# A change to a kernel

A Trainium2 kernel in raw Bass. Each change is traced through the code before it is run; then its result is given, and at the end why.

## The inputs

From the reference program:

~~~python
kernel_name = 'mk_decoder_preln_d1_seqx_r4_3567b8'
~~~

The reference program's inputs, by name, type and shape:

~~~text
x: float32 [64, 256, 256]
ctx_1024: float32 [64, 120, 256]
L0_attn_W: float32 [768, 256]
L0_attn_b: float32 [768]
L0_xattn_Wq: float32 [256, 256]
L0_xattn_Wkv: float32 [32, 256]
L0_xattn_Wc: float32 [256, 256]
L0_ffn_W_router: float32 [256, 4]
L0_ffn_W1: float32 [4, 256, 1024]
L0_ffn_b1: float32 [4, 1024]
L0_ffn_Wo: float32 [1024, 256]
L0_ffn_bo: float32 [256]
L0_ffn_ln_gamma: float32 [256]
L0_ffn_ln_beta: float32 [256]
~~~

## The kernel

This version passes the check below. Parts that the changes do not touch are left out, as marked.

~~~python
from contextlib import ExitStack
import concourse.bass as bass
from concourse import mybir
from concourse.alu_op_type import AluOpType as ALU
F32 = mybir.dt.float32
F32R = mybir.dt.float32r
BF16 = mybir.dt.bfloat16
U32 = mybir.dt.uint32
I32 = mybir.dt.int32
ACT = mybir.ActivationFunctionType
AX_X = mybir.AxisListType.X
P = 128
C = 256
KC = C // P
T = 256
NT = T // P
H = 16
D = C // H
HP = H // KC
M = 120
E = 4
I = 1024
NTERM = 6
KR = NTERM * D
# ... lines 25 to 29 left out
TS = TILE // P
MI = I // P
ROW = C + 1
# ... lines 33 to 41 left out
        self.sem = sem
        self.per_sequence = per_sequence
    def value(self, b, k=None):
        return b * self.per_sequence + (self.per_sequence if k is None else k)
def begun(b):
    return not isinstance(b, int) or b >= 0
def decoder_kernel(nc, x, ctxT, wqkvT, bqkT, bv, wqT, wkvT, wcT, w_router, w1, b1T, wo, bo, gamma, beta, consts, out):
    B = x.shape[0]
    assert B % 2 == 0 and B >= 8
    with ExitStack() as stack:
        def sb(name, shape, dt=F32):
            return stack.enter_context(nc.sbuf_tensor(name, shape, dt))
        def signal(name, per_sequence, step=1):
            return Signal(stack.enter_context(nc.semaphore(name)), per_sequence * step)
        def dma_signal(name, per_sequence):
            return [Signal(stack.enter_context(nc.semaphore(f"{name}{par}")), 16 * per_sequence) for par in range(2)]
        def semaphore(name):
            return stack.enter_context(nc.semaphore(name))
        psum = stack.enter_context(nc.psum_tensor("psum", [P, 8, 512], F32))
        S_BANKS, ST_BANKS, Y_BANKS, MISC_BANKS = (0, 1), (2, 3), (4, 5), (6, 7)
        ROOM = B * T + TILE
        rows_dram = nc.dram_tensor("rows_dram", (E * ROOM + TILE, ROW), F32).ap()
# ... lines 64 to 75 left out
        ident = consts_sb[:, 0:P]
# ... lines 77 to 79 left out
        bqk_sb = sb("bqk_sb", [P, 2 * KC])
        bv_sb = sb("bv_sb", [P, C])
        wq_sb = sb("wq_sb", [P, KC, C])
        wmk_sb = sb("wmk_sb", [P, KC, KR])
        wmv_sb = sb("wmv_sb", [P, KC, D])
        wc_sb = sb("wc_sb", [P, KC, C])
# ... lines 86 to 92 left out
        padding = sb("padding", [P, TS, ROW])
# ... lines 94 to 119 left out
        KP = during_attention("KP", [P, 2, H, T], BF16)
        V = during_attention("V", [P, 2, NT, H, 2 * D])
# ... lines 122 to 124 left out
        PA = during_attention("PA", [P, H, T])
        PB = during_attention("PB", [P, H, P])
# ... lines 127 to 130 left out
        cz = during_attention("cz", [P, NT, C])
# ... lines 132 to 138 left out
        QC = during_attention("QC", [P, 2, H, T], BF16)
# ... lines 140 to 147 left out
        cv = during_attention("cv", [P, 2, D])
        VC = during_attention("VC", [P, 2, 2 * D])
# ... lines 150 to 162 left out
        x2 = during_attention("x2", [P, 2, NT, ROW])
        rz = during_attention("rz", [P, NT, C])
# ... lines 165 to 167 left out
        rrstd = during_attention("rrstd", [P, NT])
        wr_sb = during_attention("wr_sb", [P, KC, E])
        before_bf = during_attention("before_bf", [P, P], BF16)
        prefer = consts_sb[:, 3 * P + M + 3:3 * P + M + 3 + E]
        greatest = during_attention("greatest", [P, NT])
        equal = during_attention("equal", [P, NT, E])
        chosen = during_attention("chosen", [P, NT, E])
        chosen_bf = during_attention("chosen_bf", [P, NT, E], BF16)
        place = during_attention("place", [P, NT, E])
        row_no = during_attention("row_no", [P, NT])
        row_u = during_attention("row_u", [P, 2, NT], U32)
        w1_in = during_attention("w1_in", [P, 2, W1_COLS])
# ... lines 180 to 185 stand in the diff
        w1_high = sb("w1_high", [P, 2, KC, I], F32R)
        w1_low = sb("w1_low", [P, 2, KC, I], F32R)
        wo_high = sb("wo_high", [P, MI, C], F32R)
        wo_low = sb("wo_low", [P, MI, C], F32R)
        fzT_high = sb("fzT_high", [P, KC, TILE], F32R)
        fzT_low = sb("fzT_low", [P, KC, TILE], F32R)
        hT_high = sb("hT_high", [P, MI, TILE], F32R)
        hT_low = sb("hT_low", [P, MI, TILE], F32R)
        fz = sb("fz", [P, TS, C])
        zb = sb("zb", [P, 2, TS, C])
        xb = sb("xb", [P, 2, TS, C])
        ysum = sb("ysum", [P, TS, C])
        final = sb("final", [P, 2, TS, C])
        fx = sb("fx", [P, 2, TS, ROW])
# ... lines 200 to 208 left out
        plan_step = semaphore("plan_step")
        padding_made = semaphore("padding_made")
        padded = semaphore("padded")
# ... lines 212 to 230 left out
        wo_split = semaphore("wo_split")
# ... lines 232 to 236 left out
        rzT_made = signal("rzT_made", 1)
        rzT_copied = signal("rzT_copied", 1)
        logits_made = signal("logits_made", 1)
        rank_made = signal("rank_made", 1)
        ln3_step = signal("ln3_step", 3 * NT)
        ln3_rstd = signal("ln3_rstd", 2)
        route_step = signal("route_step", 6)
        number_made = signal("number_made", 1)
        place_step = signal("place_step", 5)
        consts_in = semaphore("consts_in")
        consts_ready = semaphore("consts_ready")
# ... lines 248 to 256 stand in the diff
        x_loaded = dma_signal("x_loaded", 1)
        xres_loaded = dma_signal("xres_loaded", 1)
        ctx_loaded = dma_signal("ctx_loaded", KC)
        q_packed = dma_signal("q_packed", NTERM)
        k_packed = dma_signal("k_packed", NTERM)
        mx_packed = dma_signal("mx_packed", 2)
        cq_packed = dma_signal("cq_packed", NTERM)
        cmx_packed = dma_signal("cmx_packed", 2)
        xT_made = signal("xT_made", 1)
        q_made = signal("q_made", 1)
        k_made = signal("k_made", 1)
# ... lines 268 to 325 left out
        ln1_rstd = signal("ln1_rstd", 2)
        ln2_rstd = signal("ln2_rstd", 2)
        q_low = signal("q_low", 1)
# ... lines 329 to 331 left out
        passed_sp = semaphore("passed_sp")
        passed_pool = semaphore("passed_pool")
        passed_dve = semaphore("passed_dve")
        passed_act = semaphore("passed_act")
        def steps(eng, body):
            for i in range(-1, B + LAGS):
                body(i, i % 2)
        def runs(i, lag):
            return not isinstance(i, int) or 0 <= i - lag < B
        def tile_steps(eng, body):
            for k in range(4):
                body(k, k % 2)
            end = TILES - 1 - (TILES - 1) % 2
            with eng.Fori(4, end, 2) as k:
                body(k, 0)
                body(k + 1, 1)
            for k in range(end, TILES + 2):
                body(k, k % 2)
# ... lines 350 to 376 stand in the diff
                    sp.sem_inc(passed_sp, 1)
                sp.dma_start(x_in[:, par], x[bass.ds(b % B, 1)].rearrange("o (t p) c -> p (o t) c", p=P)).then_inc(x_loaded[par].sem, 16)
            def pack(b, par, terms, part, parts, ready, packed, dst, reader):
                sp.wait_ge(ready.sem, ready.value(b))
                sp.sem_inc(passed_sp, 1)
                if part == 0 and begun(b - 2):
                    sp.wait_ge(reader.sem, reader.value(b - 2))
                    sp.sem_inc(passed_sp, 1)
                for t in range(NTERM):
                    if terms[t] == part:
                        sp.dma_start(dst[D * t:D * t + D, par].rearrange("d h n -> d (h n)"), parts[:, part, :]).then_inc(packed[par].sem, 16)
            def load_residual(b, par):
# ... lines 389 to 392 left out
            def load_ctx(b, par):
# ... lines 394 to 396 left out
                for c in range(KC):
                    sp.dma_start(ctx_sb[:, par, c, :], by_dim(ctxT[bass.ds(b, 1)].rearrange("o r m -> (o r) m"), c)).then_inc(ctx_loaded[par].sem, 16)
# ... lines 399 to 405 left out
            def send_self_max(b, par):
# ... lines 407 to 410 left out
                for part in range(2):
                    sp.dma_start(QP[KR + part:KR + part + 1, par], mxT[H * part:H * part + H, :]).then_inc(mx_packed[par].sem, 16)
            def send_cross_max(b, par):
                sp.wait_ge(cmxT_copied.sem, cmxT_copied.value(b))
                sp.sem_inc(passed_sp, 1)
                for part in range(2):
                    sp.dma_start(QC[KR + 1 + part:KR + 2 + part, par], cmxT[H * part:H * part + H, :]).then_inc(cmx_packed[par].sem, 16)
# ... lines 418 to 427 left out
            def body(i, par):
                if runs(i, 0):
                    pack(i, par, K_PARTS, 0, k_parts, k_high, k_packed, KP, st_made)
                if runs(i, 1):
                    send_self_max(i - 1, 1 - par)
                if runs(i, -2) and begun(i):
                    load_x(i + 2, par)
                if runs(i, 0):
                    pack(i, par, K_PARTS, 1, k_parts, k_mid, k_packed, KP, st_made)
                    pack(i, par, K_PARTS, 2, k_parts, k_low, k_packed, KP, st_made)
# ... lines 438 to 441 left out
                    load_ctx(i - 1, 1 - par)
                    store_w1_piece(i - 1, 1 - par)
                if runs(i, 0):
                    load_w1_piece(i, par)
                if runs(i, 2):
                    pack(i - 2, par, Q_PARTS, 0, cq_parts, cq_high, cq_packed, QC, cst_made)
                if runs(i, 3):
                    send_cross_max(i - 3, 1 - par)
                if runs(i, 2):
                    pack(i - 2, par, Q_PARTS, 1, cq_parts, cq_mid, cq_packed, QC, cst_made)
                    pack(i - 2, par, Q_PARTS, 2, cq_parts, cq_low, cq_packed, QC, cst_made)
                if runs(i, -1):
# ... lines 454 to 467 stand in the diff
            sp.wait_ge(place_step.sem, place_step.value(B - 1))
            sp.wait_ge(kc_step.sem, kc_step.value(B - 1))
            sp.wait_ge(ln3_rstd.sem, ln3_rstd.value(B - 1))
            for par in range(2):
                sp.wait_ge(x_loaded[par].sem, x_loaded[par].value(B // 2 - 1))
                sp.wait_ge(rows_sent[par].sem, rows_sent[par].value(B // 2 - 1))
            for par in range(2):
                sp.wait_ge(w1_piece_out[par].sem, w1_piece_out[par].value(B // 2 - 1))
            sp.wait_ge(plan_step, PLAN_STEPS)
            sp.wait_ge(padding_made, 2)
            for e in range(E):
                start = sp.value_load(next_u[0:1, e:e + 1], min_val=e * ROOM, max_val=e * ROOM + B * T)
                sp.dma_start(rows_dram[bass.ds(start, TILE)].rearrange("(p j) c -> p (j c)", p=P), padding[:].rearrange("p j c -> p (j c)")).then_inc(padded, 16)
            sp.dma_start(rows_dram[E * ROOM:E * ROOM + TILE].rearrange("(p j) c -> p (j c)", p=P), padding[:].rearrange("p j c -> p (j c)")).then_inc(padded, 16)
# ... lines 482 to 508 left out
        def _(pe):
            def latest(*readers):
                for sig, b, k in readers:
                    if not isinstance(b, int) or 0 <= b < B:
                        return sig.sem, sig.value(b, k)
                return consts_ready, VECTOR_CONSTS
            def transpose(dst, src, identity):
                return pe.transpose(dst, src, identity)
            def project(bank, lhs, rhs, width, m):
                for kc in range(KC):
                    last = pe.matmul(psum[:, bank, m * width:(m + 1) * width], lhs(kc, m), rhs(kc), start=(kc == 0), stop=(kc == KC - 1))
                return last
            def turn_z(b, bank, src, ready, made):
                pe.wait_ge(ready.sem, ready.value(b))
                for c in range(KC):
                    for t in range(NT):
                        last = transpose(psum[:, bank, c * T + t * P:c * T + (t + 1) * P], src[:, t, c * P:(c + 1) * P], ident)
                last.then_inc(made.sem, 1)
            def project_q(b, m):
                if m == 0:
                    pe.wait_ge(zT_copied.sem, zT_copied.value(b))
                last = project(7, lambda kc, m: wqk_sb[:, kc, m * P:(m + 1) * P], lambda kc: zT[:, kc, :], T, m)
                if m == KC - 1:
                    last.then_inc(q_made.sem, 1)
            def project_k(b, m):
                if m == 0:
                    pe.wait_ge(q_rest_made.sem, q_rest_made.value(b))
                last = project(7, lambda kc, m: wqk_sb[:, kc, C + m * P:C + (m + 1) * P], lambda kc: zT[:, kc, :], T, m)
                if m == KC - 1:
                    last.then_inc(k_made.sem, 1)
            def project_v(i):
                pe.wait_ge(*latest((place_step, i - 5, 5), (czT_copied, i - 3, 1)))
                for t in range(NT):
                    last = project(6, lambda kc, m: zT[:, kc, m * P:(m + 1) * P], lambda kc: wv_sb[:, kc, :], C, t)
                last.then_inc(v_made.sem, 1)
            def self_for_max(i, q, n):
# ... lines 545 to 552 left out
                if n < 4:
                    for j in range(4):
                        h = 4 * n + j
                        pe.matmul(psum[:, bank, j * P:(j + 1) * P], QP[0:KR, q, h, 0:P], KP[0:KR, q, h, 0:P], start=(j == 0), stop=False, skip_group_check=True)
                    diagonal = psum[:, bank, :]
                    masks = 4
                else:
                    for j in range(2):
                        h = 2 * (n - 4) + j
                        pe.matmul(psum[:, bank, j * T:(j + 1) * T], QP[0:KR, q, h, P:T], KP[0:KR, q, h, :], start=(j == 0), stop=False, skip_group_check=True)
                    diagonal = psum[:, bank, :].rearrange("p (j k) -> p j k", j=2)[:, :, P:T]
                    masks = 2
                pe.matmul(diagonal, ident_bf[:], mask_s[:].unsqueeze(1).broadcast_to([P, masks, P]), start=False, stop=True, skip_group_check=True).then_inc(s_made.sem, 1)
# ... lines 566 to 570 left out
            def self_scores(i, par, n):
                b, q = i - 1, 1 - par
                KS = KR + 2
# ... lines 574 to 581 left out
                if r < 2:
                    for j in range(2):
                        h = 4 * g + 2 * r + j
                        pe.matmul(psum[:, bank, j * T:(j + 1) * T], KP[0:KS, q, h, 0:P], QP[0:KS, q, h, :], start=(j == 0), stop=False, skip_group_check=True)
                    diagonal = psum[:, bank, :].rearrange("p (j k) -> p j k", j=2)[:, :, 0:P]
                    masks = 2
                else:
                    for j in range(4):
                        h = 4 * g + j
                        pe.matmul(psum[:, bank, j * P:(j + 1) * P], KP[0:KS, q, h, P:T], QP[0:KS, q, h, P:T], start=(j == 0), stop=False, skip_group_check=True)
                    diagonal = psum[:, bank, :]
                    masks = 4
                pe.matmul(diagonal, ident_bf[:], mask_t[:].unsqueeze(1).broadcast_to([P, masks, P]), start=False, stop=True, skip_group_check=True).then_inc(st_made.sem, 1)
# ... lines 595 to 609 left out
            def turn_y(b, n, copied, made, src, bank):
                pe.wait_ge(copied.sem, copied.value(b, n + 1))
                for t in range(NT):
                    for j in range(2):
                        last = transpose(psum[:, bank, (2 * t + j) * P:(2 * t + j + 1) * P], src[:, 2 * n + j, t * P:(t + 1) * P], ident)
                last.then_inc(made.sem, 1)
            def project_ctx(i, q):
# ... lines 617 to 619 left out
                for kc in range(KC):
                    pe.matmul(psum[0:KR, 4, 0:M], wmk_sb[:, kc, :], ctx_sb[:, q, kc, :], start=(kc == 0), stop=(kc == KC - 1))
                for kc in range(KC):
                    last = pe.matmul(psum[0:M, 4, P:P + D], ctx_sb[:, q, kc, :], wmv_sb[:, kc, :], start=(kc == 0), stop=(kc == KC - 1))
                last.then_inc(ckv_made.sem, 1)
            def project_cq(i, m):
# ... lines 626 to 628 left out
                last = project(4, lambda kc, m: wq_sb[:, kc, m * P:(m + 1) * P], lambda kc: czT[:, kc, :], T, m)
                if m == KC - 1:
                    last.then_inc(cq_made.sem, 1)
            def match(i, par):
                pe.wait_ge(*latest((cyT_copied, i - 4, 2), (mxT_copied, i - 1, 1), (y_scaled, i - 2, 2)))
                pe.wait_ge(cq_copied.sem, cq_copied.value(i - 2))
                for t in range(NT):
                    last = project(5, lambda kc, m: cqT[:, kc * T + m * P:kc * T + (m + 1) * P], lambda kc: ctx_sb[:, par, kc, :], M, t)
# ... lines 637 to 646 left out
            def cross_for_max(i, q, n):
                b = i - 3
                KS = KR + 1
# ... lines 650 to 659 left out
                for j in range(4):
                    last = pe.matmul(psum[:, bank, j * M:(j + 1) * M], QC[0:KS, q, 4 * g + j, t * P:(t + 1) * P], KCx[0:KS, q, 0:M], start=True, stop=True)
                last.then_inc(cs_made.sem, 1)
            def cross_scores(b, q, n, free):
                KS = KR + 3
# ... lines 665 to 672 left out
                pe.matmul(psum[0:M, bank, :], KCx[0:KS, q, 0:M], QC[0:KS, q, 2 * n:2 * n + 2, :], start=True, stop=True).then_inc(cst_made.sem, 1)
# ... lines 674 to 682 left out
            def project_out(b, t):
                if t == 0:
                    pe.wait_ge(cyC_copied.sem, cyC_copied.value(b))
                last = project(6, lambda kc, m: cyC[:, kc, m * P:(m + 1) * P], lambda kc: wc_sb[:, kc, :], C, t)
                if t == NT - 1:
                    last.then_inc(o_made.sem, 1)
            def logits(i):
                b = i - 4
                pe.wait_ge(rzT_copied.sem, rzT_copied.value(b))
                for t in range(NT):
                    for kc in range(KC):
                        last = pe.matmul(psum[:, 6, t * E:(t + 1) * E], rzT[:, kc, t * P:(t + 1) * P], wr_sb[:, kc, :], start=(kc == 0), stop=(kc == KC - 1))
                last.then_inc(logits_made.sem, 1)
            def rank(i):
                b = i - 4
                pe.wait_ge(route_step.sem, route_step.value(b))
                pe.matmul(psum[:, 6, 0:E], before_bf[:], chosen_bf[:, 0, :], start=True, stop=True)
                pe.matmul(psum[:, 6, E:2 * E], before_bf[:], chosen_bf[:, 1, :], start=True, stop=False)
                pe.matmul(psum[:, 6, E:2 * E], ones_bf[:], chosen_bf[:, 0, :], start=False, stop=True)
# ... lines 702 to 708 stand in the diff
                for n in range(SLOTS):
                    if n < 8 and runs(i, 3):
                        cross_for_max(i, 1 - par, n)
                    if n >= 8 and runs(i, 0):
                        self_for_max(i, par, n - 8)
                    if n < 4 and runs(i, 4):
                        cross_scores(i - 4, par, 4 + n, None)
                    if 4 <= n < 16 and runs(i, 1):
                        self_scores(i, par, n - 4)
                    if n >= 16 and runs(i, 3):
                        cross_scores(i - 3, 1 - par, n - 16, latest((exp_done, i - 1, n - 5), (cexp_done, i - 4, n - 9)))
                    if n == 0 and runs(i, 0):
# ... lines 721 to 738 left out
                    if n == 5 and runs(i, 2):
                        pe.wait_ge(*latest((v_copied, i, 1), (place_step, i - 5, 5)))
                        turn_z(i - 2, 6, cz, ln2_step, czT_made)
# ... lines 742 to 776 left out
                    if n == 15 and runs(i, 4):
                        turn_z(i - 4, 6, rz, ln3_step, rzT_made)
                    if n == 16 and runs(i, -1):
                        project_q(i + 1, 1)
                    if n == 17 and runs(i, 1):
                        self_values(i, par, 3)
                    if n == 17 and runs(i, 4):
                        logits(i)
                    if n == 19 and runs(i, -1):
                        project_k(i + 1, 0)
                    if n == 19 and runs(i, 1):
                        turn_y(i - 1, 1, yT_copied, yt_made, yT, 5)
                    if n == 19 and runs(i, 4):
# ... lines 790 to 795 stand in the diff
            pe.wait_ge(rzT_copied.sem, rzT_copied.value(B - 1))
            pe.wait_ge(place_step.sem, place_step.value(B - 1))
            pe.wait_ge(kc_step.sem, kc_step.value(B - 1))
            pe.wait_ge(ln3_rstd.sem, ln3_rstd.value(B - 1))
            for par in range(2):
                pe.wait_ge(x_loaded[par].sem, x_loaded[par].value(B // 2 - 1))
                pe.wait_ge(rows_sent[par].sem, rows_sent[par].value(B // 2 - 1))
            def turn_tile(k, par):
                pe.wait_ge(fln_step.sem, fln_step.value(k))
                for kc in range(KC):
                    if begun(k - 1):
                        pe.wait_ge(z_low_made.sem, z_low_made.value(k - 1, kc + 1))
                    for j in range(TS):
                        last = transpose(psum[:, 6 + kc, j * P:(j + 1) * P], fz[:, j, kc * P:(kc + 1) * P], ident)
                    last.then_inc(fzT_made.sem, 1)
            def widen(k, par):
# ... lines 812 to 814 left out
                for m in range(MI):
# ... lines 816 to 820 left out
                    cols = slice(m * P, (m + 1) * P)
                    products = [pair for kc in range(KC) for pair in (
                        (w1_low[:, q, kc, cols], fzT_high[:, kc, :]),
                        (w1_high[:, q, kc, cols], fzT_low[:, kc, :]),
                        (w1_high[:, q, kc, cols], fzT_high[:, kc, :]))]
                    for n, (lhs, rhs) in enumerate(products):
                        last = pe.matmul(psum[:, bank, :], lhs, rhs, start=(n == 0), stop=(n == len(products) - 1))
                    last.then_inc(h_made.sem, 1)
            def narrow(k, par):
# ... lines 830 to 832 left out
                for half in range(2):
                    if begun(b - 1):
                        pe.wait_ge(ysum_made.sem, ysum_made.value(b - 1, half + 1))
                    for j in range(2):
                        for m in range(MI):
                            if half == 0 and j == 0:
                                pe.wait_ge(h_low_made.sem, h_low_made.value(b, m + 1))
                            rows = slice((2 * half + j) * P, (2 * half + j + 1) * P)
                            for n, (lhs, rhs) in enumerate(((hT_low[:, m, rows], wo_high[:, m, :]), (hT_high[:, m, rows], wo_low[:, m, :]), (hT_high[:, m, rows], wo_high[:, m, :]))):
                                last = pe.matmul(psum[:, 4 + half, j * C:(j + 1) * C], lhs, rhs, start=(m == 0 and n == 0), stop=(m == MI - 1 and n == 2))
# ... lines 843 to 852 left out
        def _(act):
            def copy(dst, src):
                return act.activation(dst, src, ACT.Copy)
            def copy_z(b, made, free, dst, bank, copied):
# ... lines 857 to 859 left out
                copy(dst[:].rearrange("p c n -> p (c n)"), psum[:, bank, :]).then_inc(copied.sem, 1)
            def add_bias(b, before, made, packed, parts, high, bank, bias):
# ... lines 862 to 864 left out
                for c in range(KC):
                    last = act.activation(parts[:, 0, c * T:(c + 1) * T], psum[:, bank, c * T:(c + 1) * T], ACT.Identity, bias=bqk_sb[:, bias + c:bias + c + 1])
                last.then_inc(high.sem, 1)
            def round_rest(b, made, parts, rest, mid):
                act.wait_ge(made.sem, made.value(b))
                copy(parts[:, 1, :], rest[:]).then_inc(mid.sem, 1)
            def copy_max(b, par, made, packed, mx_t, bank, copied):
# ... lines 872 to 874 left out
                copy(mx_t[:], psum[0:2 * H, bank, 0:T // 2].bitcast(BF16)).then_inc(copied.sem, 1)
            def self_exp(b, n):
# ... lines 877 to 880 left out
                if r < 2:
                    h = 4 * g + 2 * r
                    dst = PA[:, h:h + 2, :].rearrange("p h n -> p (h n)")
                else:
                    dst = PB[:, 4 * g:4 * g + 4, :].rearrange("p h n -> p (h n)")
                act.activation(dst, psum[:, ST_BANKS[n % 2], :], ACT.Exp, scale=D ** -0.5).then_inc(exp_done.sem, 1)
            def cross_exp(b, n):
# ... lines 888 to 890 left out
                act.activation(PC[0:M, 2 * n:2 * n + 2, :].rearrange("p h n -> p (h n)"), psum[0:M, ST_BANKS[n % 2], :], ACT.Exp, scale=D ** -0.5).then_inc(cexp_done.sem, 1)
            def copy_y(b, n, made, turned, dst, copied):
# ... lines 893 to 895 left out
                copy(dst[:, 2 * n:2 * n + 2, :].rearrange("p g n -> p (g n)"), psum[:, Y_BANKS[n], :]).then_inc(copied.sem, 1)
            def copy_ctx(i, par):
# ... lines 898 to 903 left out
                copy(kc32[0:KR, :], psum[0:KR, 4, 0:M]).then_inc(ckv_copied.sem, 1)
                copy(cv[0:M, par, :], psum[0:M, 4, P:P + D]).then_inc(ckv_copied.sem, 1)
            def copy_cq(i, par):
# ... lines 907 to 911 left out
                copy(cqT[:], psum[:, 4, :]).then_inc(cq_copied.sem, 1)
# ... lines 913 to 915 left out
                copy(cq_parts[:, 0, :], cqT[:]).then_inc(cq_high.sem, 1)
            def body(i, par):
                for n in range(SLOTS):
# ... lines 919 to 943 left out
                        copy_max(i - 3, 1 - par, cmxT_made, cmx_packed, cmxT, 7, cmxT_copied)
                    if n == 10 and runs(i, 2):
                        round_rest(i - 2, cq_rest_made, cq_parts, cq_rest, cq_mid)
                    if n == 11 and runs(i, 1):
                        copy_y(i - 1, 0, pv_made, yt_made, yT, yT_copied)
                    if n == 12 and runs(i, -1):
                        copy_z(i + 1, xT_made, v_made, zT, 7, zT_copied)
                    if n == 15 and runs(i, 4):
                        copy_z(i - 4, rzT_made, logits_made, rzT, 6, rzT_copied)
                    if n == 16 and runs(i, -1):
                        add_bias(i + 1, par, q_made, q_packed, q_parts, q_high, 7, 0)
                    if n == 17 and runs(i, 1):
# ... lines 956 to 966 stand in the diff
            act.wait_ge(place_step.sem, place_step.value(B - 1))
            act.wait_ge(kc_step.sem, kc_step.value(B - 1))
            act.wait_ge(ln3_rstd.sem, ln3_rstd.value(B - 1))
            for par in range(2):
                act.wait_ge(x_loaded[par].sem, x_loaded[par].value(B // 2 - 1))
                act.wait_ge(rows_sent[par].sem, rows_sent[par].value(B // 2 - 1))
            def tile_body(k, par):
                if tile_runs(k, 1):
                    b, q = k - 1, 1 - par
                    act.wait_ge(w1_loaded[q].sem, w1_loaded[q].value(b // 2))
                    if begun(b - 1):
# ... lines 978 to 982 left out
                if tile_runs(k, 0):
                    if begun(k - 1):
                        act.wait_ge(h_made.sem, h_made.value(k - 1))
                    for kc in range(KC):
                        act.wait_ge(fzT_made.sem, fzT_made.value(k, kc + 1))
                        copy(fzT_high[:, kc, :], psum[:, 6 + kc, :]).then_inc(z_high_made.sem, 1)
            tile_steps(act, tile_body)
        @block.vector
        def _(dve):
# ... lines 992 to 1005 left out
            assert made[0] == VECTOR_CONSTS
            def ln_statistics(b, src, st, mean_var, step, NT=NT):
                for t in range(NT):
                    dve.bn_stats(st[:, t, :], src[:, t, :]).then_inc(step.sem, 1)
# ... lines 1010 to 1013 left out
            def ln_normalize(b, src, dst, mean_var, step, rs, rstd_made, NT=NT):
                dve.wait_ge(rstd_made.sem, rstd_made.value(b))
                for t in range(NT):
                    dve.tensor_scalar(dst[:, t, :], src[:, t, :], mean_var[:, t, 0:1], rs[:, t:t + 1], ALU.subtract, ALU.mult).then_inc(step.sem, 1)
# ... lines 1018 to 1039 left out
            def ln1_normalize(b, par):
                if begun(b - 1):
                    dve.wait_ge(xT_made.sem, xT_made.value(b - 1))
                ln_normalize(b, x_in[:, par], z, mv, ln1_step, rstd, ln1_rstd)
            def subtract_high(b, high, low, mid, parts, rest, bank, bias, rest_made):
# ... lines 1045 to 1048 left out
                for c in range(KC):
                    cols = slice(c * T, (c + 1) * T)
                    last = dve.scalar_tensor_tensor(rest[:, cols], psum[:, bank, cols], bqk_sb[:, bias + c:bias + c + 1], parts[:, 0, cols], ALU.add, ALU.subtract)
                last.then_inc(rest_made.sem, 1)
            def add_v_bias(i, par):
# ... lines 1054 to 1056 left out
                for t in range(NT):
                    last = dve.tensor_tensor(V[:, par, t, :, 0:D], psum[:, 6, t * C:(t + 1) * C].rearrange("p (h d) -> p h d", h=H),
                                             bv_sb[:].rearrange("p (h d) -> p h d", h=H), ALU.add)
                last.then_inc(v_copied.sem, 1)
            def scale_rows(b, n, made, free, rs, summed, dst, scaled, bank):
                heads = psum[:, bank, :].rearrange("p (t h e) -> p t h e", t=NT, e=2 * D)
                half = slice(n * (H // 2), (n + 1) * (H // 2))
                dve.wait_ge(made.sem, made.value(b, n + 1))
                dve.reciprocal(rs[:, :, half], heads[:, :, :, D]).then_inc(summed.sem, 1)
# ... lines 1066 to 1068 left out
                dve.tensor_tensor(dst[:, :, n * P:(n + 1) * P].rearrange("p t (h d) -> p t h d", d=D), heads[:, :, :, 0:D],
                                  rs[:, :, half].unsqueeze(3).broadcast_to([P, NT, H // 2, D]), ALU.mult).then_inc(scaled.sem, 1)
# ... lines 1071 to 1078 left out
            def ln2_normalize(b, q):
                if begun(b - 1):
                    dve.wait_ge(czT_made.sem, czT_made.value(b - 1))
                ln_normalize(b, x1[:, q], cz, cmv, ln2_step, crstd, ln2_rstd)
# ... lines 1083 to 1106 left out
            def weigh(i, par):
# ... lines 1108 to 1112 left out
                dve.tensor_scalar(KCx[KR:KR + 1, par, 0:M], psum[KR:KR + 1, 4, P:P + M], 0.0, NEG, ALU.is_equal, ALU.mult).then_inc(kmask_made.sem, 1)
# ... lines 1114 to 1117 left out
                dve.tensor_scalar(VC[0:M, par, 0:D], cv[0:M, par, :], cnt_sb[0:M, 0:1], None, ALU.mult).then_inc(vc_made.sem, 1)
                dve.tensor_copy(VC[0:M, par, D:D + 1], cnt_sb[0:M, :]).then_inc(vc_made.sem, 1)
# ... lines 1120 to 1127 left out
            def ln3_normalize(i, par):
# ... lines 1129 to 1131 left out
                ln_normalize(b, x2[:, q, :, 0:C], rz, rmv, ln3_step, rrstd, ln3_rstd)
            def route(i, par):
# ... lines 1134 to 1136 left out
                def spread(a):
                    return a[:].unsqueeze(2).broadcast_to([P, NT, E])
# ... lines 1139 to 1142 left out
                dve.tensor_tensor(equal[:], equal[:], prefer.unsqueeze(1).broadcast_to([P, NT, E]), ALU.mult).then_inc(route_step.sem, 1)
# ... lines 1144 to 1151 left out
            def find_rows(i, par):
# ... lines 1153 to 1156 left out
                dve.tensor_tensor(place[:], psum[:, 6, 0:NT * E].rearrange("p (t e) -> p t e", t=NT), next_row[:].unsqueeze(1).broadcast_to([P, NT, E]), ALU.add).then_inc(place_step.sem, 1)
# ... lines 1158 to 1203 left out
                        scale_rows(i - 1, 0, yt_made, None, rsum, rsum_made, y, y_scaled, 4)
                    if n == 17 and runs(i, -1):
                        subtract_high(i + 1, q_high, q_low, q_mid, q_parts, q_rest, 7, 0, q_rest_made)
                    if n == 18 and runs(i, 4):
                        route(i, par)
                    if n == 19 and runs(i, 0):
                        split_max(i, max_done, negmax, mx2, mxT_made, mx_split)
                    if n == 19 and runs(i, 4):
                        find_rows(i, par)
            dve.wait_ge(consts_ready, VECTOR_CONSTS)
            ln1_statistics(0, 0)
# ... lines 1215 to 1220 stand in the diff
                ins.then_inc(plan_step, 1)
                planned[0] += 1
                dve.wait_ge(plan_step, planned[0])
            first_row = consts_sb[:, NEXT_ROW:NEXT_ROW + E]
            tile_nos = consts_sb[:, TILE_NOS:TILE_NOS + TILES]
            dve.wait_ge(place_step.sem, place_step.value(B - 1))
            plan(dve.tensor_tensor(count_f[:], next_row[:], first_row, ALU.subtract))
            plan(dve.tensor_scalar(count_i[:], count_f[:], float(TILE - 1), None, ALU.add))
            plan(dve.tensor_scalar(count_i[:], count_i[:], TILE.bit_length() - 1, None, ALU.logical_shift_right))
            plan(dve.tensor_copy(tiles_f[:], count_i[:]))
            plan(dve.tensor_scalar(jump[:], tiles_f[:], -float(TILE), float(ROOM), ALU.mult, ALU.add))
            for e in range(1, E):
                plan(dve.tensor_tensor(tiles_f[:, e:e + 1], tiles_f[:, e:e + 1], tiles_f[:, e - 1:e], ALU.add))
            plan(dve.tensor_scalar(tile_row[:], tile_nos, float(TILE), None, ALU.mult))
# ... lines 1235 to 1237 left out
                if e:
                    plan(dve.tensor_tensor(tile_expert[:], tile_expert[:] if e > 1 else past[:, 0, :], past[:, e, :], ALU.add))
            plan(dve.tensor_scalar(tile_row_u[:, 0:TILES], tile_row[:], float(E * ROOM), None, ALU.min))
            plan(dve.tensor_scalar(tile_expert_u[:, 0:TILES], tile_expert[:], float(E - 1), None, ALU.min))
            plan(dve.tensor_copy(next_u[:], next_row[:]))
            assert planned[0] == PLAN_STEPS
            dve.wait_ge(rank_made.sem, rank_made.value(B - 1))
            dve.wait_ge(rzT_copied.sem, rzT_copied.value(B - 1))
            dve.wait_ge(place_step.sem, place_step.value(B - 1))
            dve.wait_ge(kc_step.sem, kc_step.value(B - 1))
            dve.wait_ge(ln3_rstd.sem, ln3_rstd.value(B - 1))
# ... lines 1249 to 1255 stand in the diff
                for n in range(2):
                    dve.wait_ge(wo_split, n + 1)
                    dve.tensor_tensor(wo_low[:, 4 * n:4 * n + 4, :], wo_sb[:, 4 * n:4 * n + 4, :], wo_high[:, 4 * n:4 * n + 4, :], ALU.subtract).then_inc(wo_split, 1)
            def tile_statistics(k, par):
                dve.wait_ge(fx_loaded[par].sem, fx_loaded[par].value(k // 2))
                ln_statistics(k, fx[:, par, :, 0:C], fstats, fmv, fln_step, TS)
            def tile_normalize(k, par):
                if begun(k - 1):
                    dve.wait_ge(fzT_made.sem, fzT_made.value(k - 1))
                    dve.wait_ge(zb_made.sem, zb_made.value(k - 1))
                ln_normalize(k, fx[:, par, :, 0:C], fz, fmv, fln_step, frstd, fln_rstd, TS)
            def split_z(k, par):
                for kc in range(KC):
                    dve.wait_ge(z_high_made.sem, z_high_made.value(k, kc + 1))
                    dve.tensor_tensor(fzT_low[:, kc, :], psum[:, 6 + kc, :], fzT_high[:, kc, :], ALU.subtract).then_inc(z_low_made.sem, 1)
# ... lines 1271 to 1273 left out
            def add_z(b, par):
# ... lines 1275 to 1277 left out
                for half in range(2):
                    dve.wait_ge(ffn_made.sem, ffn_made.value(b, half + 1))
                    dve.tensor_tensor(ysum[:, 2 * half:2 * half + 2, :], psum[:, 4 + half, :].rearrange("p (j c) -> p j c", j=2), zb[:, par, 2 * half:2 * half + 2, :], ALU.add).then_inc(ysum_made.sem, 1)
            def out_statistics(b, rows):
                for j in rows:
# ... lines 1283 to 1289 left out
            def center(b, rows):
                for j in rows:
# ... lines 1292 to 1307 left out
            def tile_body(k, par):
# ... lines 1309 to 1321 left out
                if isinstance(k, int) and k == 0:
# ... lines 1323 to 1335 left out
        def _(pool):
# ... lines 1337 to 1354 left out
            def split_k(i, par):
                b, q = i - 2, par
                R = slice(0, KR)
# ... lines 1358 to 1373 left out
                for k, op in enumerate(chain):
# ... lines 1375 to 1386 left out
                pool.sem_inc(passed_pool, 1)
                pool.tensor_tensor(w1_rest[:, par], w1_in[:, par], w1_up[:, par], ALU.subtract).then_inc(w1_piece_split.sem, 1)
            def make_low(b, mid, parts, rest, low):
                pool.wait_ge(mid.sem, mid.value(b))
                pool.sem_inc(passed_pool, 1)
                pool.tensor_tensor(parts[:, 2, :], rest[:], parts[:, 1, :], ALU.subtract).then_inc(low.sem, 1)
            def body(i, par):
                if runs(i, 2):
                    root(i - 2, ln2_step, cmv, crstd, ln2_rstd, LN_EPS)
                if runs(i, 0):
                    make_low(i, k_mid, k_parts, k_rest, k_low)
                if runs(i, 2):
# ... lines 1399 to 1404 stand in the diff
                    root(i - 4, ln3_step, rmv, rrstd, ln3_rstd, LN_EPS)
                if runs(i, 0):
                    split_w1_piece(i, par)
                if runs(i, -1):
# ... lines 1409 to 1414 stand in the diff
            pool.wait_ge(gpsimd_consts, 1)
            pool.memset(V[:, 0, :, :, D:D + 1], 1.0).then_inc(gpsimd_consts, 1)
            pool.wait_ge(gpsimd_consts, 2)
            pool.memset(V[:, 1, :, :, D:D + 1], 1.0).then_inc(gpsimd_consts, 1)
            pool.wait_ge(gpsimd_consts, 3)
            pool.memset(VC[:], 0.0).then_inc(gpsimd_consts, 1)
# ... lines 1421 to 1435 stand in the diff
            pool.wait_ge(place_step.sem, place_step.value(B - 1))
            pool.wait_ge(kc_step.sem, kc_step.value(B - 1))
            pool.wait_ge(ln3_rstd.sem, ln3_rstd.value(B - 1))
            for par in range(2):
                pool.wait_ge(x_loaded[par].sem, x_loaded[par].value(B // 2 - 1))
                pool.wait_ge(rows_sent[par].sem, rows_sent[par].value(B // 2 - 1))
            def send_tile(b, par):
                pool.wait_ge(numbers_made.sem, numbers_made.value(b))
                pool.sem_inc(passed_pool, 1)
                for j in range(TS):
                    pool.wait_ge(final_made.sem, final_made.value(b, j + 1))
                    pool.sem_inc(passed_pool, 1)
                    pool.indirect_dma_start(out=out.rearrange("b t c -> (b t) c"), out_offset=bass.IndirectOffsetOnAxis(ap=number_u[:, par, j:j + 1], axis=0),
                                            in_=final[:, par, j, :], in_offset=None, bounds_check=B * T - 1, oob_is_err=False).then_inc(sent[par].sem, 16)
            def tile_body(k, par):
                if tile_runs(k, 0):
# ... lines 1452 to 1456 left out
                    pool.tensor_tensor(zb[:, par], fz[:], bo_sb[:].unsqueeze(1).broadcast_to([P, TS, C]), ALU.add).then_inc(zb_made.sem, 1)
# ... lines 1458 to 1461 left out
                if tile_runs(k, 0):
# ... lines 1463 to 1467 left out
                    pool.tensor_tensor(xb[:, par], fx[:, par, :, 0:C], beta_sb[:].unsqueeze(1).broadcast_to([P, TS, C]), ALU.add).then_inc(xb_made.sem, 1)
# ... lines 1469 to 1487 left out
def layout(inputs):
# ... lines 1489 to 1500 left out
    for t, part in enumerate(K_PARTS):
        consts[D * t:D * t + D, 3 * P + M + part] = 1.0
# ... lines 1503 to 1507 left out
    return {
# ... lines 1509 to 1511 left out
        "bqkT": c(i["L0_attn_b"][:2 * C].reshape(2 * KC, P).T),
        "bv": c(i["L0_attn_b"][2 * C:].reshape(1, C)),
        "wqT": c(i["L0_xattn_Wq"].T),
        "wkvT": c(i["L0_xattn_Wkv"].T),
        "wcT": c(i["L0_xattn_Wc"].T),
        "w_router": c(i["L0_ffn_W_router"]),
# ... lines 1518 to 1525 left out
~~~

## The check

Each version is built for the chip and then run in the instruction-level simulator with its race detector on. The run must end, and the outputs must be finite and agree with the reference within bounds. A version can fail by a data race, a semaphore race, a deadlock, NaN or inf, wrong values, a read of memory that it has not written, or a refusal by the build. The simulator fills memory that was never written with NaN and refuses most reads of bytes that still belong to an earlier tile. The race detector takes semaphore waits and drains, with what follows from them, as order. Queue order serves between TensorE's matmuls and transposes, except in the row-tile case below; on another engine it does not order a compute instruction's write after an earlier compute instruction's read, whatever the distance. It also counts as data races, when nothing orders them, two engines on one PSUM bank and 32-partition quadrant, reads included; two matmuls from different row tiles of one tiling mode into one bank and quadrant; and two Pool instructions in which different Q7 cores both read or both write the same 16 partitions, the cores being counted from each operand's start partition. A wait on an engine's compute instruction covers its earlier compute instructions. Most reads of SBUF or PSUM bytes last written under another tensor's name are refused, padding included.

## Change 1, to the kernel above

~~~diff
--- before.py
+++ after.py
@@ -180,6 +180,8 @@
         w1_up = during_attention("w1_up", [P, 2, W1_COLS], F32R)
         w1_rest = during_attention("w1_rest", [P, 2, W1_COLS], F32R)
         wqk_in = PA[:].rearrange("p h n -> p (h n)")[:, 0:KC * 2 * C].rearrange("p (c n) -> p c n", c=KC)
+        bias_row = rz[0:1].rearrange("p t c -> p (t c)")
+        bias_by_dim = cz[0:1].rearrange("p t c -> p (t c)")
         wq_in = PC[:].rearrange("p h n -> p (h n)")[:, 0:KC * C].rearrange("p (c n) -> p c n", c=KC)
         attention_stack.close()
         hT = sb("hT", [P, MI, TILE])
@@ -248,9 +250,14 @@
         VECTOR_CONSTS = 9
         gpsimd_consts = semaphore("gpsimd_consts")
         GPSIMD_CONSTS = 7
-        N_FIRST_LOADS = 3 + 2 * KC * HP
+        N_FIRST_LOADS = 3 + 2 * KC
         first_weights_in = semaphore("first_weights_in")
-        N_WEIGHT_LOADS = 7 + KC * (1 + NTERM)
+        N_WEIGHT_LOADS = 3 + KC * (1 + NTERM)
+        bias_ordered = semaphore("bias_ordered")
+        bias_turned = semaphore("bias_turned")
+        bias_made = semaphore("bias_made")
+        N_LATE_LOADS = 4
+        late_weights_in = semaphore("late_weights_in")
         wqk_by_dim = semaphore("wqk_by_dim")
         wq_by_dim = semaphore("wq_by_dim")
         weights_in = semaphore("weights_in")
@@ -350,27 +357,24 @@
         def tile_runs(k, lag):
             return not isinstance(k, int) or 0 <= k - lag < TILES
         block = stack.enter_context(nc.Block())
+        def by_dim(rows, c):
+            return rows.rearrange("(h c d) n -> c d h n", c=KC, d=D)[c]
         @block.sync
         def _(sp):
-            def by_dim(rows, c):
-                return rows.rearrange("(h c d) n -> c d h n", c=KC, d=D)[c]
             sp.dma_start(consts_sb[:], consts).then_inc(consts_in, 16)
-            setup = [
+            first_loads = [
                 (wqk_in, wqkvT[:, 0:2 * C].rearrange("(c p) n -> p c n", p=P)),
+            ] + [(bias_row[:, n * P:(n + 1) * P], bqkT[:, n].unsqueeze(0)) for n in range(2 * KC)] + [
                 (wv_sb[:], wqkvT[:, 2 * C:3 * C].rearrange("(c p) n -> p c n", p=P)),
                 (bv_sb[:], bv.broadcast_to([P, C])),
-            ] + [(bqk_sb[h:P:HP, w * KC + c:w * KC + c + 1], bqkT.rearrange("(b c d) (w a) -> w a b c d", c=KC, d=D, w=2)[w, h // (HP // KC), h % (HP // KC), c].unsqueeze(1))
-                 for w in range(2) for c in range(KC) for h in range(HP)] + [
-                (wq_in, wqT.rearrange("(c p) n -> p c n", p=P)),
-                (wc_sb[:], wcT.rearrange("(c p) n -> p c n", p=P)),
+            ]
+            late_loads = [
                 (wo_sb[:], wo.rearrange("(m p) n -> p m n", p=P)),
                 (bo_sb[:], bo.broadcast_to([P, C])),
                 (gamma_sb[:], gamma.broadcast_to([P, C])),
                 (beta_sb[:], beta.broadcast_to([P, C])),
-                (wr_sb[:], w_router.rearrange("(c p) n -> p c n", p=P)),
-            ] + [(wmv_sb[:, c, :], by_dim(wkvT, c)[:, :, D:2 * D]) for c in range(KC)] + [
-                (wmk_sb[:, c, D * t:D * t + D], by_dim(wkvT, c)[:, :, 0:D]) for t in range(NTERM) for c in range(KC)]
-            assert len(setup) == N_FIRST_LOADS + N_WEIGHT_LOADS
+            ]
+            assert len(first_loads) == N_FIRST_LOADS and len(late_loads) == N_LATE_LOADS
             def load_x(b, par):
                 if begun(b - 2):
                     sp.wait_ge(ln1_step.sem, ln1_step.value(b - 2))
@@ -454,14 +458,13 @@
                     pack(i + 1, 1 - par, Q_PARTS, 0, q_parts, q_high, q_packed, QP, st_made)
                     pack(i + 1, 1 - par, Q_PARTS, 1, q_parts, q_mid, q_packed, QP, st_made)
                     pack(i + 1, 1 - par, Q_PARTS, 2, q_parts, q_low, q_packed, QP, st_made)
+                if i == 4:
+                    for dst, src in late_loads:
+                        sp.dma_start(dst, src).then_inc(late_weights_in, 16)
             load_x(0, 0)
-            for n, (dst, src) in enumerate(setup):
-                if n < N_FIRST_LOADS:
-                    sp.dma_start(dst, src, allow_slow_non_contiguous=True).then_inc(first_weights_in, 16)
-                else:
-                    sp.dma_start(dst, src).then_inc(weights_in, 16)
-                if n == N_FIRST_LOADS - 1:
-                    load_x(1, 1)
+            for dst, src in first_loads:
+                sp.dma_start(dst, src, allow_slow_non_contiguous=True).then_inc(first_weights_in, 16)
+            load_x(1, 1)
             steps(sp, body)
             sp.wait_ge(rank_made.sem, rank_made.value(B - 1))
             sp.wait_ge(rzT_copied.sem, rzT_copied.value(B - 1))
@@ -702,7 +705,9 @@
                 pe.matmul(psum[:, 6, 2 * E:3 * E], ones_bf[:], chosen_bf[:, 0, :], start=True, stop=False)
                 pe.matmul(psum[:, 6, 2 * E:3 * E], ones_bf[:], chosen_bf[:, 1, :], start=False, stop=True).then_inc(rank_made.sem, 1)
             def body(i, par):
-                if isinstance(i, int) and i == 1:
+                if i == 1:
+                    pe.wait_ge(gpsimd_consts, 6)
+                if i == 2:
                     pe.wait_ge(weights_in, 16 * N_WEIGHT_LOADS)
                     pe.wait_ge(wq_by_dim, KC)
                     pe.wait_ge(gpsimd_consts, GPSIMD_CONSTS)
@@ -790,6 +795,10 @@
                         rank(i)
             pe.wait_ge(consts_ready, VECTOR_CONSTS)
             pe.wait_ge(first_weights_in, 16 * N_FIRST_LOADS)
+            pe.wait_ge(bias_ordered, 2)
+            for n in range(2 * KC):
+                last = transpose(psum[:, 0, n:n + 1], bias_by_dim[:, n * P:(n + 1) * P], ident[0:1, 0:1])
+            last.then_inc(bias_turned, 1)
             pe.wait_ge(wqk_by_dim, 2 * KC)
             steps(pe, body)
             pe.wait_ge(rank_made.sem, rank_made.value(B - 1))
@@ -956,11 +965,23 @@
                         copy_y(i - 1, 1, pv_made, yt_made, yT, yT_copied)
                     if n == 18 and runs(i, -1):
                         round_rest(i + 1, q_rest_made, q_parts, q_rest, q_mid)
+            weight_loads = [
+                (wq_in, wqT.rearrange("(c p) n -> p c n", p=P)),
+                (wc_sb[:], wcT.rearrange("(c p) n -> p c n", p=P)),
+                (wr_sb[:], w_router.rearrange("(c p) n -> p c n", p=P)),
+            ] + [(wmv_sb[:, c, :], by_dim(wkvT, c)[:, :, D:2 * D]) for c in range(KC)] + [
+                (wmk_sb[:, c, D * t:D * t + D], by_dim(wkvT, c)[:, :, 0:D]) for t in range(NTERM) for c in range(KC)]
+            assert len(weight_loads) == N_WEIGHT_LOADS
+            for dst, src in weight_loads:
+                act.dma_start(dst, src).then_inc(weights_in, 16)
             act.wait_ge(first_weights_in, 16 * N_FIRST_LOADS)
             for kc in range(KC):
                 for w in range(2):
                     copy(wqk_sb[:, kc, w * C:(w + 1) * C].rearrange("p (c d h) -> p c d h", c=KC, d=D),
                          wqk_in[:, kc, w * C:(w + 1) * C].rearrange("p (h c d) -> p c d h", c=KC, d=D)).then_inc(wqk_by_dim, 1)
+            act.wait_ge(bias_turned, 1)
+            copy(bqk_sb[:], psum[:, 0, 0:2 * KC]).then_inc(bias_made, 1)
+            act.wait_ge(bias_made, 1)
             steps(act, body)
             act.wait_ge(rank_made.sem, rank_made.value(B - 1))
             act.wait_ge(rzT_copied.sem, rzT_copied.value(B - 1))
@@ -1215,6 +1236,10 @@
             ln1_normalize(0, 0)
             dve.wait_ge(gpsimd_consts, 3)
             dve.wait_ge(first_weights_in, 16 * N_FIRST_LOADS)
+            for w in range(2):
+                half = slice(w * C, (w + 1) * C)
+                dve.tensor_copy(bias_by_dim[:, half].rearrange("o (c d h) -> o c d h", c=KC, d=D), bias_row[:, half].rearrange("o (h c d) -> o c d h", c=KC, d=D)).then_inc(bias_ordered, 1)
+            dve.wait_ge(bias_made, 1)
             steps(dve, body)
             planned = [0]
             def plan(ins):
@@ -1249,7 +1274,7 @@
             for par in range(2):
                 dve.wait_ge(x_loaded[par].sem, x_loaded[par].value(B // 2 - 1))
                 dve.wait_ge(rows_sent[par].sem, rows_sent[par].value(B // 2 - 1))
-            dve.wait_ge(weights_in, 16 * N_WEIGHT_LOADS)
+            dve.wait_ge(late_weights_in, 16 * N_LATE_LOADS)
             def split_wo():
                 for n in range(2):
                     dve.tensor_copy(wo_high[:, 4 * n:4 * n + 4, :], wo_sb[:, 4 * n:4 * n + 4, :]).then_inc(wo_split, 1)
@@ -1399,6 +1424,8 @@
                     split_k(i, par)
                 if runs(i, -1) and begun(i):
                     root(i + 1, ln1_step, mv, rstd, ln1_rstd, LN_EPS)
+                if i == 0:
+                    second_constants()
                 if runs(i, 2):
                     make_low(i - 2, cq_mid, cq_parts, cq_rest, cq_low)
                 if runs(i, 4):
@@ -1409,6 +1436,18 @@
                     make_low(i + 1, q_mid, q_parts, q_rest, q_low)
                 if runs(i, 4):
                     send_rows(i, par)
+            def second_constants():
+                pool.wait_ge(weights_in, 16 * N_WEIGHT_LOADS)
+                for kc in range(KC):
+                    pool.tensor_copy(wq_sb[:, kc, :].rearrange("p (c d h) -> p c d h", c=KC, d=D), wq_in[:, kc, :].rearrange("p (h c d) -> p c d h", c=KC, d=D)).then_inc(wq_by_dim, 1)
+                pool.wait_ge(wq_by_dim, KC)
+                pool.wait_ge(ln1_rstd.sem, ln1_rstd.value(1))
+                pool.memset(QC[KR:KR + 1], 1.0).then_inc(gpsimd_consts, 1)
+                pool.wait_ge(gpsimd_consts, GPSIMD_CONSTS)
+                pool.memset(padding[:, :, 0:C], 0.0).then_inc(padding_made, 1)
+                pool.memset(padding[:, :, C:ROW], float(B * T)).then_inc(padding_made, 1)
+                pool.wait_ge(gpsimd_consts, GPSIMD_CONSTS)
+                pool.wait_ge(padding_made, 2)
             pool.wait_ge(consts_ready, VECTOR_CONSTS)
             root(0, ln1_step, mv, rstd, ln1_rstd, LN_EPS)
             pool.memset(V[:], 0.0).then_inc(gpsimd_consts, 1)
@@ -1421,15 +1460,8 @@
             pool.wait_ge(gpsimd_consts, 4)
             pool.memset(KCx[KR:P], 1.0).then_inc(gpsimd_consts, 1)
             pool.wait_ge(gpsimd_consts, 5)
-            pool.memset(QC[KR:KR + 1], 1.0).then_inc(gpsimd_consts, 1)
+            pool.memset(KP[KR:P], 1.0).then_inc(gpsimd_consts, 1)
             pool.wait_ge(gpsimd_consts, 6)
-            pool.memset(KP[KR:P], 1.0).then_inc(gpsimd_consts, 1)
-            pool.wait_ge(gpsimd_consts, GPSIMD_CONSTS)
-            pool.wait_ge(weights_in, 16 * N_WEIGHT_LOADS)
-            for kc in range(KC):
-                pool.tensor_copy(wq_sb[:, kc, :].rearrange("p (c d h) -> p c d h", c=KC, d=D), wq_in[:, kc, :].rearrange("p (h c d) -> p c d h", c=KC, d=D)).then_inc(wq_by_dim, 1)
-            pool.memset(padding[:, :, 0:C], 0.0).then_inc(padding_made, 1)
-            pool.memset(padding[:, :, C:ROW], float(B * T)).then_inc(padding_made, 1)
             steps(pool, body)
             pool.wait_ge(rank_made.sem, rank_made.value(B - 1))
             pool.wait_ge(rzT_copied.sem, rzT_copied.value(B - 1))
~~~

### Trace

1. The diff, hunk by hunk.
- Hunk 1: new views `bias_row` (partition 0 of `rz`, 512 fp32) and `bias_by_dim` (partition 0 of `cz`, 512 fp32).
- Hunk 2: `N_FIRST_LOADS` = 3 + 4 = 7, `N_WEIGHT_LOADS` = 3 + 2·7 = 17, `N_LATE_LOADS` = 4; new semaphores `bias_ordered`, `bias_turned`, `bias_made`, `late_weights_in`.
- Hunk 3: `by_dim` moves out; the SP list splits into `first_loads` and `late_loads`; the bias lands in `bias_row`.
- Hunk 4: late loads issue at `i == 4`; `load_x(1, 1)` follows the first loads.
- Hunk 5: PE waits on `gpsimd_consts` 6 at `i == 1`; the waits on `weights_in`, `wq_by_dim` and 7 move to `i == 2`.
- Hunk 6: four PE transposes into bank 0, columns 0 to 3.
- Hunk 7: ACT issues 17 weight DMAs and copies bank 0 into `bqk_sb`.
- Hunk 8: DVE reorders `bias_row` into `bias_by_dim`, waits on `bias_made`.
- Hunk 9: DVE's tail waits on `late_weights_in` instead of `weights_in`.
- Hunks 10 to 12: the `wq_sb` copies, the `QC` memset and the `padding` memsets move into `second_constants()` at `i == 0`; the `KP` memset becomes increment 6.

2. Counts. `first_loads` holds 1 + 4 + 2 = 7 entries, full value 112. `weight_loads` holds 3 + 2 + 12 = 17, full value 272. `late_loads` holds 4, value 64. `steps` uses a Python `range`, so `i == 4` fires once, as B ≥ 8. Every printed wait asks for the full total. `gpsimd_consts` runs V 1, 2, 3, VC 4, KCx 5, KP 6, QC 7, which matches `GPSIMD_CONSTS = 7`.

3. Bias values. `bqkT[p, n]` = b[128n + p], so `bias_row[128n + p]` = b in natural order, index w·256 + h·32 + c·16 + d with h < 8. The copy writes `(c d h)` order: position c·128 + d·8 + h. Transpose n = w·KC + c puts that on partition d·8 + h, column w·KC + c. The old DMA wrote `bqk_sb[h:P:HP, w * KC + c]`, partition h + 8d, from row b·32 + c·16 + d of column 2w + a with h = 4a + b, that is b[w·256 + 128a + 32b + 16c + d] = b[w·256 + 32h + 16c + d]. The two layouts agree.

4. Transpose operands. The input is [1, 128] on partition 0, the identity `ident[0:1, 0:1]`, the output [128, 1] fp32 in PSUM, a whole 4-byte word each. All four start on partition 0, so they share a row tile and queue order serves. Nothing accumulates. The Trainium skill, page "PSUM — Partial Sum Buffer", states that four transposes packed in one bank, all with the first flag, are fine because nothing accumulates. Whether the builder takes a one-partition transpose, the Trainium skill does not say.

5. Bias chain order. DMA → `dve.wait_ge(first_weights_in, 112)` → copies → `pe.wait_ge(bias_ordered, 2)` → `act.wait_ge(bias_turned, 1)` → copy → `bias_made` waited on by ACT and DVE before `add_bias` and `subtract_high`. The two DVE copies touch disjoint halves. All 512 words of both views are written under the names `rz` and `cz` before the read.

6. Does PE rewrite bank 0 while ACT reads it? Bank 0 is an S bank, first reused by `self_for_max(0)` at i = 0, n = 8. At i = −1, `project_q(0, 0)` waits on `zT_copied`, raised by `copy_z` in ACT's body, which comes after `act.wait_ge(bias_made, 1)`. That closes it. The same chain orders ACT's reads of `wqk_in` as before. The later writes of `cz` and `rz` are on DVE after `dve.wait_ge(bias_made, 1)`, which follows the PE read of `cz` and, through `bias_ordered`, DVE's own read of `rz`.

7. Can the start deadlock? DVE does `ln1_normalize(0, 0)`, needing Pool's first `root`, which is unchanged. ACT's DMAs carry no wait. In `second_constants`, Pool waits on `weights_in` (free-running DMAs) and on `ln1_rstd.value(1)`. At i = 0 `runs(0, -1) and begun(0)` holds, so `root(1, ...)` is issued just above; its two increments give 4 = 1·2 + 2. PE meets 6 from Pool's prologue and 7 after Pool's i = 0, whose earlier work, `make_low(0, k_mid)` and `root(1)`, depends only on steps up to i = 0 elsewhere. No cycle appears.

8. Does PE use weights before its wait at `i == 2`? At i = 1 the printed body runs lags −1, 0 and 1: self attention only. `logits`, `project_out` and the cross products have lags 3 and 4 or sit with sequence i − 2. `project_ctx(i, q)` reads `wmk_sb` and `wmv_sb`; SP's `load_ctx(i - 1, 1 - par)` loads sequence 0 at i = 1. `split_k` uses b = i − 2, q = par under `runs(i, 2)`, and `copy_ctx(i, par)` writes `cv[0:M, par]`, read by `weigh` with the same par. Yet `project_ctx` takes an argument named `q`, which in `self_scores` stands for 1 − par. The call and its lag are in left-out lines 721 to 776. `KP[0:KR]` read at i = 0 excludes the memset rows; `KP[0:KR + 2]` at i = 1 is covered by 6.

9. `QC` row KR. The memset writes partition 96; SP's packs write rows 0 to 95 and rows 97, 98. PE reads row 96 from i = 3, after 7. `wq_in` aliases `PC`: Pool's reads end at `wq_by_dim` 2, PE waits on that at i = 2, and `cross_exp` writes `PC` only after `cst_made` from i ≥ 3.

10. Pool neighbours. The rule counts cores from each operand's start partition, so the `QC[96:97]` memset uses core 0 on partitions 96 to 111, where full-width writes use core 6. Before it stand `wait_ge(wq_by_dim, KC)` and the `ln1_rstd` wait, and a wait on a Pool compute instruction covers Pool's earlier compute instructions. After it stands `wait_ge(gpsimd_consts, 7)`. The `padding` memsets both start at 0. The `KP[96:128]` memset sits between the waits for 5 and 6. These close.

11. Late loads. `wo_sb` is read by `split_wo` after `late_weights_in` 64, as are DVE's uses of `gamma_sb` in the tile loop. Pool reads `bo_sb` and `beta_sb` without its own wait. For `zb`, `fz` comes from `tile_normalize` on DVE, after the wait; the Pool wait on it is in left-out lines 1452 to 1456. The `xb` add at k = 0 follows the `zb` add in Pool's `tile_body`, so a wait taken there precedes it. The allocation of these four tensors is left out; they were loaded at the start before, so they live beside the attention tensors and alias none.

12. DVE no longer waits on `weights_in`; no printed DVE line reads those tensors. Pool's final wait on semaphores and SP's `padding_made` 2 are still met, by two increments.

13. Weighing. No printed line shows a fault. The open points, in order of meeting: the builder's handling of the one-partition transpose, then the lag of `project_ctx` against the moved `weights_in` wait, then Pool's reads of `bo_sb` and `beta_sb`. The riskiest new printed access is ACT's read of bank 0 against `self_for_max(0)`, closed by `pe.wait_ge(zT_copied.sem, zT_copied.value(b))` in `project_q`. The forecast is a pass, with a data race as the likeliest alternative.

Verdict before the run: it passes the check (chance of passing: 66 in 100).

### Result

The version passed the check. It also gave the right result on a Trainium2 chip.

## Why change 1 passed

A near version failed with a data race:

~~~text
RaceCondition: Serialization hazard (Pool instruction with Q7 core 0 writing SBUF partitions 96-111 then Pool instruction with Q7 core 6 writing SBUF partitions 96-111): the earlier instruction is Pool instruction #13 and engine Pool is only synchronized with Pool instructions through #12 when the current instruction issues; two Q7 cores both reading, or both writing, the same 16 SBUF partitions at the same time can corrupt data and hang the Pool engine (seen on trn2 hardware). Make the Pool engine wait for the earlier instruction's completion before it issues the current one.
Earlier instruction:
[cut]
~~~

From that version to this one:

~~~diff
--- before.py
+++ after.py
@@ -1438,11 +1438,15 @@
                     send_rows(i, par)
             def second_constants():
-                pool.wait_ge(gpsimd_consts, 6)
                 pool.wait_ge(weights_in, 16 * N_WEIGHT_LOADS)
                 for kc in range(KC):
                     pool.tensor_copy(wq_sb[:, kc, :].rearrange("p (c d h) -> p c d h", c=KC, d=D), wq_in[:, kc, :].rearrange("p (h c d) -> p c d h", c=KC, d=D)).then_inc(wq_by_dim, 1)
+                pool.wait_ge(wq_by_dim, KC)
+                pool.wait_ge(ln1_rstd.sem, ln1_rstd.value(1))
                 pool.memset(QC[KR:KR + 1], 1.0).then_inc(gpsimd_consts, 1)
+                pool.wait_ge(gpsimd_consts, GPSIMD_CONSTS)
                 pool.memset(padding[:, :, 0:C], 0.0).then_inc(padding_made, 1)
                 pool.memset(padding[:, :, C:ROW], float(B * T)).then_inc(padding_made, 1)
+                pool.wait_ge(gpsimd_consts, GPSIMD_CONSTS)
+                pool.wait_ge(padding_made, 2)
             pool.wait_ge(consts_ready, VECTOR_CONSTS)
             root(0, ln1_step, mv, rstd, ln1_rstd, LN_EPS)
@@ -1458,4 +1462,5 @@
             pool.wait_ge(gpsimd_consts, 5)
             pool.memset(KP[KR:P], 1.0).then_inc(gpsimd_consts, 1)
+            pool.wait_ge(gpsimd_consts, 6)
             steps(pool, body)
             pool.wait_ge(rank_made.sem, rank_made.value(B - 1))
~~~

The likeliest break was Pool's memsets that start at partition `KR` = 96. The deciding rule comes from the check and the message: cores are counted from each operand's start partition, and two different Q7 cores writing the same 16 partitions need a wait between them. `pool.memset(KP[KR:P], 1.0)` thus writes 96-111 with core 0, and a full-width write uses core 6.

In the passing kernel `pool.wait_ge(gpsimd_consts, GPSIMD_CONSTS)` followed that memset. Here `pool.wait_ge(gpsimd_consts, 6)` stands right after it. The near version had that wait only inside `second_constants()`, at `i == 0`.

The message does not name the pair. Instruction #13 is likely the `KP` memset, since the wait for 5 covers its predecessor, matching "through #12". The later instruction is likely `make_low` writing `q_parts[:, 2, :]` at i = −1; its wait on `q_mid` carries no order from the memset. The waits around the `QC[KR:KR + 1]` memset close the same hazard; dropping only those was not run.

On trn2 this has been seen to corrupt data and hang the engine, as the message says. The right result on the chip concerns this version only; the near version on the chip was not run.

The trace in hindsight. The forecast was right. Step 10 decided it: it applied the core-counting rule and found the `KP` memset "between the waits for 5 and 6", and the `QC` memset fenced on both sides. Step 13 ranked ACT's read of bank 0 as the riskiest access, while the near version broke at the Pool memset. Steps 6, 8 and 11 rested partly on left-out lines: the bank of `self_for_max` and the `project_q(0, 0)` call, the lag of `project_ctx`, and the waits before `bo_sb`, `beta_sb` and `gamma_sb` are read. The result settles the three open doubts for the check: the one-partition transpose builds, and no race arose at `project_ctx` or at Pool's reads of the late loads.

To carry over. When Pool setup instructions are moved or reordered in raw Bass, find each Pool write that starts above partition 0 and check that a wait separates it from the full-width Pool writes before and after it, including the first ones in the loop body.
